# A change to a kernel

A Trainium2 kernel in raw Bass. Each change is traced through the code before it is run; then its result is given, and at the end why.

## The inputs

From the reference program:

~~~python
kernel_name = 'mk_xattn_ffn_d1_seqx_r4_45d182'
~~~

The reference program's inputs, by name, type and shape:

~~~text
x: float32 [32, 128, 256]
ctx_2048: float32 [32, 128, 512]
mask_BxS2_fk1: float32 [32, 128]
L0_xattn_W_src: float32 [512, 512]
L0_xattn_b_src: float32 [512]
L0_xattn_W_tgt: float32 [256, 256]
L0_xattn_b_tgt: float32 [256]
L0_xattn_W_out: float32 [256, 512]
L0_xattn_b_out: float32 [256]
L0_ffn_w1_w: float32 [1024, 256]
L0_ffn_w1_s: float32 [1024]
L0_ffn_w2_w: float32 [1024, 256]
L0_ffn_w2_s: float32 [1024]
L0_ffn_h1_w: float32 [1024, 1024]
L0_ffn_h1_s: float32 [1024]
L0_ffn_h2_w: float32 [1024, 1024]
L0_ffn_h2_s: float32 [1024]
L0_ffn_w3_w: float32 [256, 1024]
L0_ffn_w3_s: float32 [256]
~~~

## The kernel

This version passes the check below. Parts that the changes do not touch are left out, as marked.

~~~python
import numpy as np
import concourse.bass as bass
from concourse import mybir
from contextlib import ExitStack
F32, F32R, I32 = mybir.dt.float32, mybir.dt.float32r, mybir.dt.int32
U16, BF16 = mybir.dt.uint16, mybir.dt.bfloat16
ALU, ACT, AX = mybir.AluOpType, mybir.ActivationFunctionType, mybir.AxisListType
P = 128
B, D, DC, HID = 32, 256, 512, 1024
HEADS, DH = 8, 32
NB = 2
T = NB * P
TILES = B // NB
KD, KC, KH = D // P, DC // P, HID // P
ROWS = P // DH
SCALE = 1.0 / float(np.sqrt(DH))
EPS = 1e-5
CH = 1024
CHUNKS = 2 * KD + 2 * KH + KH * D // CH
EARLY = 2 * KD
WARM = 10
PAD = 8
MASKED = -3.0e38
# ... lines 24 to 30 stand in the diff
    gate_done=4, up_done=4, sil_ready=8, g_ready=8, mid_done=8, gelu_ready=16,
    hi_ready=12, h_ready=12, out_done=2, scaled=1, y_ready=2, stored=16,
)
def program(nc, x, ctxT, mask_row, mask_col, wsT, wvT, wtT, woT, b_cols, b_v, b_out, w1T, w2T, h1T, h2T,
            w3T, s_cols, s3, out):
    st = ExitStack()
    with st:
        def sb(name, shape, dt=F32):
            return st.enter_context(nc.sbuf_tensor(name, shape, dt))
# ... lines 40 to 48 left out
        WK, WV = sb("WK", [P, KC, D]), sb("WV", [P, KC, D])
        WQ, WO = sb("WQ", [P, KD, D]), sb("WO", [P, 2 * KD, D])
        bcols = sb("bcols", [P, 2 * KD])
        scols = sb("scols", [P, 4 * KH])
        bv_bc, bo_bc, s3_bc = sb("bv_bc", [P, D]), sb("bo_bc", [P, D]), sb("s3_bc", [P, D])
        ident = sb("ident", [P, P])
        neg_half = sb("neg_half", [P, NB])
        act_set = sb("act_set", [P, 1])
        low_bits, low_most, most = sb("low_bits", [P, CHUNKS]), sb("low_most", [P, 2]), sb("most", [1, 2])
        look_out = sb("look_out", [P, 2, CH], BF16)
        flag = sb("flag", [1, 2], I32)
        x_in, xb, cT = sb("x_in", [P, NB, D]), sb("xb", [P, NB, D]), sb("cT", [P, KC, T])
        mrow, mcol, mbias = sb("mrow", [P, T]), sb("mcol", [P, NB]), sb("mbias", [P, T])
# ... lines 62 to 65 left out
        xn, xnT, xnO = sb("xn", [P, NB, D]), sb("xnT", [P, KD, T]), sb("xnO", [P, KD, T])
        kT, qT = sb("kT", [P, KD, T]), sb("qT", [P, KD, T])
        vb, v = sb("vb", [P, NB, D]), sb("v", [P, NB, D])
# ... lines 69 to 83 left out
        cT_1 = tile1_home[:, 0:KC, :]
        x_in_1 = tile1_home[:, KC:KC + NB * D // T, :]
        mrow_1 = mrow_home[:, 0, :]
        def cT_of(a):
            return cT_1 if isinstance(a, int) and a == 1 else cT[:]
        def x_of(a):
            return x_in_1 if isinstance(a, int) and a == 1 else x_in[:]
        def mrow_of(a):
            return mrow_1 if isinstance(a, int) and a == 1 else mrow[:]
        F = [st.enter_context(nc.psum_tensor(f"F{i}", [P, 2, T], F32)) for i in range(2)]
        G = [st.enter_context(nc.psum_tensor(f"G{i}", [P, 2 * T], F32)) for i in range(2)]
# ... lines 95 to 103 stand in the diff
            return G[0][:].rearrange("p (h t) -> p h t", h=2), G[1][:].rearrange("p (h t) -> p h t", h=2)
        def sem(name):
            return st.enter_context(nc.semaphore(name))
# ... lines 107 to 109 left out
        ctx_loaded_1 = sem("ctx_loaded_1")
        mrow_loaded = sem("mrow_loaded")
        mrow_loaded_1 = sem("mrow_loaded_1")
        mcol_loaded = sem("mcol_loaded")
# ... lines 114 to 120 left out
        xt_done = sem("xt_done")
        k_done = sem("k_done")
        q_done = sem("q_done")
        v_done = sem("v_done")
        xnT_ready = sem("xnT_ready")
        xnO_ready = sem("xnO_ready")
        kT_ready = sem("kT_ready")
        qT_ready = sem("qT_ready")
        vb_ready = sem("vb_ready")
        v_ready = sem("v_ready")
        scores_done = sem("scores_done")
        masked = sem("masked")
# ... lines 133 to 136 left out
        probs_ready = sem("probs_ready")
        pt_done = sem("pt_done")
        ptA_ready = sem("ptA_ready")
        ptV_ready = sem("ptV_ready")
# ... lines 141 to 146 left out
        x1_ready = sem("x1_ready")
# ... lines 148 to 156 left out
        sil_ready = sem("sil_ready")
        g_ready = sem("g_ready")
# ... lines 159 to 161 left out
        h_ready = sem("h_ready")
# ... lines 163 to 166 left out
        consts_ready = sem("consts_ready")
        act_set_ready = sem("act_set_ready")
        wk_loaded = sem("wk_loaded")
        wq_loaded = sem("wq_loaded")
        wv_loaded = sem("wv_loaded")
        wo_loaded = sem("wo_loaded")
        bias_loaded = sem("bias_loaded")
        bv_loaded = sem("bv_loaded")
        bo_loaded = sem("bo_loaded")
        scales_loaded = sem("scales_loaded")
        s3_loaded = sem("s3_loaded")
        chunk_loaded = [sem(f"chunk_loaded{n}") for n in range(CHUNKS)]
        chunk_cast = sem("chunk_cast")
# ... lines 180 to 185 stand in the diff
        stats_seen = sem("stats_seen")
        def at(name, tile, k):
            value = tile * PER[name] + k
            return max(value, 0) if isinstance(value, int) else value
        big = ((w1T, W1_raw, W1), (w2T, W2_raw, W2), (h1T, H1_raw, H1), (h2T, H2_raw, H2), (w3T, W3_raw, W3))
# ... lines 191 to 198 stand in the diff
            else:
                engine.wait_ge(x_loaded, 16 if isinstance(a, int) and a == 0 else at("x_loaded", a - 1, 16))
        def wait_ctx(engine, a):
            if isinstance(a, int) and a == 1:
                engine.wait_ge(ctx_loaded_1, 16)
            else:
                engine.wait_ge(ctx_loaded, 16 if isinstance(a, int) and a == 0 else at("ctx_loaded", a - 1, 16))
        def wait_mrow(engine, a):
            if isinstance(a, int) and a == 1:
# ... lines 208 to 210 left out
        def low_halves(n):
            return chunks[n][1].bitcast(U16).rearrange("p k (m two) -> p (k m) two", two=2)[:, :, 0]
        block = st.enter_context(nc.Block())
        @block.sync
        def _(sp):
# ... lines 216 to 218 left out
            def load_mask_row(m):
                last = 0 if isinstance(m, int) and m == 2 else m - 1
# ... lines 221 to 244 left out
            def tile(f, a, m):
# ... lines 246 to 248 left out
                if a is not None:
                    turn_p(a, 0)
                    turn_p(a, 1)
                if m is not None:
# ... lines 253 to 255 left out
            def load_chunks(ns):
                for n in ns:
# ... lines 258 to 280 stand in the diff
            load_mask_row(2)
# ... lines 282 to 305 stand in the diff
                tile(i, i + 1, i + 3)
            tile(TILES - 3, TILES - 2, None)
# ... lines 308 to 312 left out
        def _(pe):
            mm = nc.tensor.matmul
# ... lines 315 to 370 stand in the diff
                                     kT[rows, c, j * P:(j + 1) * P], start=True, stop=True)
# ... lines 372 to 378 stand in the diff
                    ins.then_inc(pt_done, 1)
            def attend_0(j):
                pe.wait_ge(v_ready, at("v_ready", 0, 2))
                pe.wait_ge(ptA_ready, j + 1)
                pe.wait_ge(ptV_ready, j + 1)
                for c in range(KD):
                    for r in range(ROWS):
                        h = c * ROWS + r
                        ins = mm(tail_banks[j][r * DH:(r + 1) * DH, c * P:(c + 1) * P], v[:, j, h * DH:(h + 1) * DH],
                                 pr[j][:, r, c, :], start=True, stop=True)
                ins.then_inc(av_done, 1)
            def out_proj_x_0(j):
                pe.wait_ge(xnO_ready, at("xnO_ready", 0, 1))
                pe.wait_ge(wo_loaded, 16)
# ... lines 393 to 399 stand in the diff
                pe.wait_ge(upd_ready, at("upd_ready", 0, j + 1))
                for k in range(KD):
                    ins = mm(o_banks[j][:, 0:D], upd[:, j, k, :], WO[:, KD + k, :], start=False, stop=k == KD - 1)
                ins.then_inc(o_done, 1)
            def transpose_x2_0(j):
                pe.wait_ge(xn2_ready, at("xn2_ready", 0, j + 1))
                for c in range(KD):
                    ins = nc.tensor.transpose(tail_banks[j][:, c * P:(c + 1) * P], xn2[:, j, c * P:(c + 1) * P], ident[:])
                ins.then_inc(x2t_done, 1)
            def attend(a):
                pe.wait_ge(v_ready, at("v_ready", a, 2))
# ... lines 411 to 414 left out
                for j in range(NB):
                    pe.wait_ge(p_loaded[j], at("p_loaded", a - 1, 64))
                    for c in range(KD):
                        for r in range(ROWS):
                            h = c * ROWS + r
                            to = G[0][r * DH:(r + 1) * DH, (j * KD + c) * P:(j * KD + c + 1) * P]
                            ins = mm(to.rearrange("p (t b) -> p t b", t=ROWS), v[:, j, h * DH:(h + 1) * DH],
# ... lines 422 to 437 left out
            def transpose_x2(a):
                pe.wait_ge(xn2_ready, at("xn2_ready", a, 2))
                pe.wait_ge(upd_ready, at("upd_ready", a, 2))
                for j in range(NB):
                    for c in range(KD):
                        ins = nc.tensor.transpose(G[0][:, c * T + j * P:c * T + (j + 1) * P],
                                                  xn2[:, j, c * P:(c + 1) * P], ident[:])
                ins.then_inc(x2t_done, 2)
            def part_product(bank, W, k, cols, part, first, last, general):
                if general:
                    return mm(bank, W[1][:, k, cols], part[:, k, :].bitcast(F32), start=first, stop=last)
                return mm(bank, W[0][:, k, cols], part[:, k, :], start=first, stop=last)
            def ffn_group(bank, W, cols, hi, lo, general, ready=None):
                kk = W[0].shape[1]
                for k in range(kk):
                    if ready is not None:
                        ready(k)
                    part_product(bank, W, k, cols, hi, k == 0, False, general)
                    ins = part_product(bank, W, k, cols, lo, False, k == kk - 1, general)
                return ins
# ... lines 458 to 464 stand in the diff
                elif q > 1:
                    pe.wait_ge(sil_ready, at("sil_ready", f, 2 * q - 2))
                for h in range(2):
                    cols = slice((2 * q + h) * P, (2 * q + h + 1) * P)
                    ins = ffn_group(gate_bank[:, h, :], (W1, W1_raw), cols, x2h, x2l, general)
# ... lines 470 to 475 stand in the diff
                    pe.wait_ge(g_ready, at("g_ready", f, 2 * q - 2))
                for h in range(2):
                    cols = slice((2 * q + h) * P, (2 * q + h + 1) * P)
                    ins = ffn_group(up_bank[:, h, :], (W2, W2_raw), cols, x2h, x2l, general)
                ins.then_inc(up_done, 1)
            def middle(f, q, half, general):
                W, hi, lo = ((H1, H1_raw), hAh, hAl) if q < 8 else ((H2, H2_raw), hBh, hBl)
                if half == 0 and q in (4, 8) and isinstance(f, int) and f == 0:
                    pe.wait_ge(chunk_cast, EARLY + (q // 4) * KH)
                if half == 0 and q == 4:
                    pe.wait_ge(sil_ready, at("sil_ready", f, KH))
# ... lines 487 to 494 left out
                ins = ffn_group(F[q % 2][:, half, :], W, slice(m * P, (m + 1) * P), hi, lo, general, ready)
                if half:
                    ins.then_inc(mid_done, 1)
            def ffn_out(f, general):
                if isinstance(f, int) and f == 0:
                    pe.wait_ge(chunk_cast, CHUNKS)
                for j, ks in ((0, range(6)), (1, range(6)), (0, (6, 7)), (1, (6, 7))):
                    if ks[0] == 0:
                        pe.wait_ge(gelu_ready, at("gelu_ready", f, 14 + 2 * j))
                    for k in ks:
                        if j == 0 and k % 2 == 0:
                            pe.wait_ge(h_ready, at("h_ready", f, 8 + k // 2 + 1))
                        for q, h in enumerate((hAh, hAl)):
                            first, last = k == 0 and q == 0, k == KH - 1 and q == 1
                            lhsT = h[:, k, j * P:(j + 1) * P]
                            if general:
                                ins = mm(F[j][:, 0, :], lhsT.bitcast(F32), W3_raw[:, k, :], start=first, stop=last)
                            else:
                                ins = mm(F[j][:, 0, :], lhsT, W3[:, k, :], start=first, stop=last)
                    if ks[-1] == KH - 1:
                        ins.then_inc(out_done, 1)
            def gates_part(f, a, n, general):
                first = isinstance(f, int) and f == 0
                if a is not None and not first:
# ... lines 519 to 527 stand in the diff
                    project_k(n, 0)
                    project_k(n, 1)
                    project_q(n)
                    project_v(n)
            def middle_part(f, a, general):
                for q in range(4, 12):
                    for half in range(2):
                        if a is not None and (q, half) == (8, 0):
                            attend(a)
                            out_proj(a)
                        if a is not None and (q, half) == (10, 0):
                            transpose_x2(a)
                        middle(f, q, half, general)
                ffn_out(f, general)
# ... lines 542 to 558 stand in the diff
                with pe.Fori(1, TILES - 2) as i:
                    gates_part(i, i + 1, i + 2, general)
                    middle_part(i, i + 1, general)
                gates_part(TILES - 2, TILES - 1, None, general)
# ... lines 563 to 600 stand in the diff
                act.wait_ge(mid_done, at("mid_done", f, q - 3))
                for m in (0, 1):
                    col = KH + 2 * q + m
                    fn(g[:, q % 2, m, :], F[q % 2][:, m, :], ACT.Gelu,
                       scale=scols[:, col:col + 1]).then_inc(gelu_ready, 1)
            def copy_xnT(a):
# ... lines 607 to 613 stand in the diff
                fn(xnO[:], xnT[:], ACT.Copy).then_inc(xnO_ready, 1)
            def exps(a, j):
                act.wait_ge(negmax_ready, at("negmax_ready", a, j + 1))
                for r in range(ROWS):
                    for c in range(KD):
                        h = r * KD + c
                        ins = fn(pr[j][:, r, c, :], pr[j][:, r, c, :], ACT.Exp, bias=nmx[:, j, h:h + 1],
                                 scale=SCALE, accum_out=den[:, j, h:h + 1])
                ins.then_inc(exp_ready, 1)
            def scale_v(a):
                act.wait_ge(vb_ready, at("vb_ready", a, 1))
                act.wait_ge(mcol_loaded, at("mcol_loaded", a, 16))
                act.wait_ge(av_done, at("av_done", a - 1, 2))
                for j in range(NB):
                    fn(v[:, j, :], vb[:, j, :], ACT.Copy, scale=mcol[:, j:j + 1]).then_inc(v_ready, 1)
# ... lines 629 to 631 left out
            def copy_upd_0(j):
                act.wait_ge(av_done, at("av_done", 0, j + 1))
                fn(upd[:, j].rearrange("p c t -> p (c t)"), tail_banks[j][:, 0:KD * P], ACT.Copy).then_inc(upd_ready, 1)
# ... lines 635 to 642 left out
            def x2_hi(a):
                act.wait_ge(x2t_done, at("x2t_done", a, 2))
                act.wait_ge(up_done, at("up_done", a - 1, 4))
                fn(x2h[:].rearrange("p c t -> p (c t)"), G[0][:], ACT.Copy).then_inc(x2hi_ready, 2)
            def look(ns):
                for n in ns:
                    act.wait_ge(chunk_loaded[n], 16)
                    looked = on_act.index(n)
                    act.wait_ge(act_looked, max(looked - 1, 0))
                    fn(look_out[:, looked % 2, :], low_halves(n), ACT.Copy,
                       accum_out=low_bits[:, n:n + 1]).then_inc(act_looked, 1)
            def tile(f, a, n):
                first = isinstance(f, int) and f == 0
# ... lines 656 to 671 stand in the diff
                        copy_upd(a)
                        if n is not None:
                            scale_v(n)
                    if n is not None and q == 8:
                        keep_xnT(n)
                    if a is not None and q == 9:
                        x2_hi(a)
            act.wait_ge(consts_ready, 2)
# ... lines 680 to 698 stand in the diff
            tile(TILES - 2, TILES - 1, None)
            tile(TILES - 1, None, None)
        @block.vector
        def _(dve):
            V = nc.vector
            def keep_residual(f):
                dve.wait_ge(x1_ready, at("x1_ready", f, 2))
                dve.wait_ge(y_ready, at("y_ready", f - 1, 2))
                V.tensor_copy(res[:], x1[:]).then_inc(res_ready, 1)
            def ln1_stats(a):
# ... lines 709 to 713 left out
                for j in range(NB):
                    V.bn_aggr(mv1[:, j, :], st1[:, j, :]).then_inc(stats1, 1)
                dve.wait_ge(stats1, at("stats1", a, 4))
                V.tensor_scalar_add(ve1[:], mv1[:, :, 1], EPS).then_inc(veps1, 1)
            def ln1_apply(a):
                dve.wait_ge(rstd1, at("rstd1", a, 1))
                dve.wait_ge(xt_done, at("xt_done", a - 1, 1))
                for j in range(NB):
                    V.tensor_scalar(xn[:, j, :], x_of(a)[:, j, :], mv1[:, j, 0:1], rs1[:, j:j + 1],
                                        ALU.subtract, ALU.mult).then_inc(xn_ready, 1)
            def mask_bias(a):
# ... lines 725 to 733 stand in the diff
            def bias_mask_q(a):
                dve.wait_ge(q_done, at("q_done", a, 1))
# ... lines 736 to 742 stand in the diff
                dve.wait_ge(v_ready, at("v_ready", a - 1, 2))
# ... lines 744 to 749 stand in the diff
                dve.wait_ge(mask_bias_ready, at("mask_bias_ready", a, 1))
                bias = mbias[:, j * P:(j + 1) * P].unsqueeze(1).unsqueeze(1).broadcast_to([P, ROWS, KD, P])
                V.tensor_tensor(pr[j][:], S[:, :, j, :, :], bias, ALU.add).then_inc(masked, 1)
            def row_max(a, j):
                dve.wait_ge(masked, at("masked", a, j + 1))
                V.tensor_reduce(mx[:, j, :], pr[j][:].rearrange("p r c s -> p (r c) s"),
                                AX.X, ALU.max).then_inc(max_ready, 1)
                dve.wait_ge(max_ready, at("max_ready", a, j + 1))
                dve.wait_ge(exp_ready, at("exp_ready", a - 1, j + 1))
                V.tensor_scalar_mul(nmx[:, j, :], mx[:, j, :], -SCALE).then_inc(negmax_ready, 1)
# ... lines 760 to 818 left out
            def gate_times_up(f, q):
                _, up_bank = gate_banks(q)
                dve.wait_ge(up_done, at("up_done", f, q + 1))
                dve.wait_ge(h_ready, at("h_ready", f, max(q - 1, 0)))
                for p in (2 * q, 2 * q + 1):
                    dve.wait_ge(sil_ready, at("sil_ready", f, p + 1))
                    V.scalar_tensor_tensor(g[:, q % 2, p % 2, :], up_bank[:, p % 2, :], scols[:, KH + p:KH + p + 1],
                                               sil[:, p % 4, :], ALU.mult, ALU.mult).then_inc(g_ready, 1)
            def split(f, q):
                hi, lo = ((hAh, hAl), (hBh, hBl), (hAh, hAl))[q // 4]
                pair = slice(2 * (q % 4), 2 * (q % 4) + 2)
                if q < 4:
                    dve.wait_ge(g_ready, at("g_ready", f, 2 * q + 2))
                    dve.wait_ge(out_done, at("out_done", f - 1, 2))
                elif q < 8:
                    dve.wait_ge(gelu_ready, at("gelu_ready", f, 2 * (q - 4) + 2))
                    dve.wait_ge(mid_done, at("mid_done", f - 1, 8))
                    if q == 4 and isinstance(f, int) and f == 0:
                        dve.wait_ge(xb_ready, at("xb_ready", 1, 2))
                else:
                    dve.wait_ge(gelu_ready, at("gelu_ready", f, 2 * (q - 4) + 2))
                    dve.wait_ge(mid_done, at("mid_done", f, 4))
                V.tensor_copy(hi[:, pair, :], g[:, q % 2, :, :]).then_inc(hi_ready, 1)
                dve.wait_ge(hi_ready, at("hi_ready", f, q + 1))
                V.tensor_tensor(lo[:, pair, :], g[:, q % 2, :, :], hi[:, pair, :].bitcast(F32),
                                ALU.subtract).then_inc(h_ready, 1)
            def scale_out(f, j):
                dve.wait_ge(out_done, at("out_done", f, j + 1))
                dve.wait_ge(stored[j], at("stored", f - 1, 16))
                V.tensor_tensor(y[:, j, :], F[j][:, 0, :], s3_bc[:], ALU.mult).then_inc(scaled[j], 1)
            def add_residual(f, j):
                dve.wait_ge(scaled[j], at("scaled", f, 1))
                V.tensor_tensor(y[:, j, :], y[:, j, :], res[:, j, :], ALU.add).then_inc(y_ready, 1)
            def look(n):
                dve.wait_ge(chunk_loaded[n], 16)
                V.tensor_reduce(low_bits[:, n:n + 1], low_halves(n), AX.X, ALU.max).then_inc(dve_looked, 1)
# ... lines 855 to 911 stand in the diff
                    turn_blocks(a, 0)
                    normalise(a, 1)
                    turn_blocks(a, 1)
                for q in range(4, 8):
                    split(f, q)
                if a is not None:
                    residual_ln2_stats(a)
                    ln2_apply(a)
                split(f, 8)
                split(f, 9)
                if a is not None:
                    x2_lo(a)
                split(f, 10)
                if m is not None:
                    ln1_stats(m)
                    ln1_apply(m)
                split(f, 11)
# ... lines 929 to 931 left out
                add_residual(f, 1)
            ln1_stats(0)
# ... lines 934 to 965 stand in the diff
            with dve.Fori(1, TILES - 3) as i:
                tile(i, i + 1, i + 2, i + 3)
# ... lines 968 to 971 left out
        def _(pool):
            Gp = nc.gpsimd
            def inverse_std1(a):
                pool.wait_ge(veps1, at("veps1", a, 1))
                Gp.tensor_tensor(rs1[:], ve1[:], neg_half[:], ALU.pow).then_inc(rstd1, 1)
            def add_bias(a):
                wait_x(pool, a)
                pool.wait_ge(x1_ready, at("x1_ready", a - 1, 2))
                pool.wait_ge(bo_loaded, 16)
                for j in range(NB):
                    Gp.tensor_tensor(xb[:, j, :], x_of(a)[:, j, :], bo_bc[:], ALU.add).then_inc(xb_ready, 1)
            def inverse_std2(a):
                pool.wait_ge(veps2, at("veps2", a, 2))
                Gp.tensor_tensor(rs2[:], ve2[:], neg_half[:], ALU.pow).then_inc(rstd2, 2)
            def inverse_std2_0(j):
                pool.wait_ge(veps2, at("veps2", 0, j + 1))
                Gp.tensor_tensor(rs2[:, j:j + 1], ve2[:, j:j + 1], neg_half[:, 0:1], ALU.pow).then_inc(rstd2, 1)
# ... lines 989 to 997 stand in the diff
            def tile(a, n, m):
                inverse_std2(a)
                if n is not None:
# ... lines 1001 to 1029 stand in the diff
                tile(a, a + 1, a + 2)
            tile(TILES - 2, TILES - 1, None)
# ... lines 1032 to 1058 left out
    ins = [nc.dram_tensor(n, a.shape, mybir.dt.from_np(a.dtype), kind="ExternalInput").ap() for n, a in arrays.items()]
# ... lines 1060 to 1063 left out
~~~

## The check

Each version is built for the chip and then run in the instruction-level simulator with its race detector on. The run must end, and the outputs must be finite and agree with the reference within bounds. A version can fail by a data race, a semaphore race, a deadlock, NaN or inf, wrong values, a read of memory that it has not written, or a refusal by the build. The simulator fills memory that was never written with NaN and refuses most reads of bytes that still belong to an earlier tile.

## Change 1, to the kernel above

~~~diff
--- before.py
+++ after.py
@@ -24,7 +24,7 @@
 PER = dict(
     x_loaded=16, ctx_loaded=16, mrow_loaded=16, mcol_loaded=16,
     xn_ready=2, mask_bias_ready=1, stats1=4, veps1=1, rstd1=1, xb_ready=2, res_ready=1,
-    xt_done=1, k_done=1, q_done=1, v_done=1, xnT_ready=1, xnO_ready=1, kT_ready=2, qT_ready=2, vb_ready=1, v_ready=2,
+    xt_done=1, k_done=2, q_done=1, v_done=1, xnT_ready=1, xnO_ready=1, kT_ready=2, qT_ready=2, vb_ready=1, v_ready=2,
     scores_done=1, masked=2, max_ready=2, negmax_ready=2, exp_ready=2, recip=2, probs_ready=2,
     pb_ready=2, p_written=16, p_loaded=64, av_done=2, upd_ready=2,
     o_done=2, x1_ready=2, stats2=4, veps2=2, rstd2=2, xn2_ready=2, x2t_done=2, x2hi_ready=2, x2_ready=2,
@@ -95,9 +95,17 @@
         S = st.enter_context(nc.psum_tensor("S", [P, ROWS, NB, KD, P], F32))
         def s_bank(r):
             return S[:, r].rearrange("p j c s -> p (j c s)")
-        p_banks = [[F[c][:].rearrange("p h t -> p (h t)") for c in range(KD)], [s_bank(0), s_bank(1)]]
+        def f_bank(i):
+            return F[i][:].rearrange("p h t -> p (h t)")
+        p_banks = [[s_bank(0), s_bank(1)], [f_bank(0), f_bank(1)]]
         tail_banks = [s_bank(2), s_bank(3)]
-        o_banks = [G[0], G[1]]
+        o_banks = [G[0][:], s_bank(0)]
+        def xt_bank(a):
+            return f_bank(0) if isinstance(a, int) and a == 1 else G[0][:]
+        def q_bank(a):
+            return f_bank(1) if isinstance(a, int) and a == 1 else G[0][:]
+        def v_bank(a):
+            return f_bank(0) if isinstance(a, int) and a == 0 else G[1][:]
         def gate_banks(q):
             if q % 2:
                 return F[0][:], F[1][:]
@@ -180,6 +188,8 @@
         raw_loaded = sem("raw_loaded")
         act_looked = sem("act_looked")
         dve_looked = sem("dve_looked")
+        pool_looked = sem("pool_looked")
+        bv_masked = sem("bv_masked")
         counted = sem("counted")
         low_summed = sem("low_summed")
         flag_ready = sem("flag_ready")
@@ -191,8 +201,9 @@
         chunks = [(src[:, k:k + CH // W.shape[2], :], raw[:, k:k + CH // W.shape[2], :], W[:, k:k + CH // W.shape[2], :])
                   for src, raw, W in big for k in range(0, W.shape[1], CH // W.shape[2])]
         assert len(chunks) == CHUNKS
-        on_act = [0, 1, 2, 4, 5, 6, 8, 9, 10, 12, 13, 14, 15, 16]
-        on_dve = [3, 7, 11, 17, 18, 19, 20, 21]
+        on_act = [0, 1, 2, 3, 4, 5, 8, 9, 10, 11, 12, 13, 14, 15, 16]
+        on_dve = [6, 7, 17, 18, 20]
+        on_pool = [19, 21]
         def wait_x(engine, a):
             if isinstance(a, int) and a == 1:
                 engine.wait_ge(x_loaded_1, 16)
@@ -258,23 +269,23 @@
                     src, raw, _ = chunks[n]
                     sp.dma_start(raw, src).then_inc(chunk_loaded[n], 16)
             sp.dma_start(x_in[:], x[0]).then_inc(x_loaded, 16)
+            sp.dma_start(WQ[:], wtT).then_inc(wq_loaded, 16)
             sp.dma_start(cT[:], ctxT[0]).then_inc(ctx_loaded, 16)
             sp.dma_start(WK[:], wsT).then_inc(wk_loaded, 16)
             sp.dma_start(mrow[:], mask_row[0:1].broadcast_to([P, T])).then_inc(mrow_loaded, 16)
             sp.dma_start(bcols[:], b_cols).then_inc(bias_loaded, 16)
-            sp.dma_start(WQ[:], wtT).then_inc(wq_loaded, 16)
+            load_chunks(range(EARLY))
             sp.dma_start(WV[:], wvT).then_inc(wv_loaded, 16)
-            load_chunks(range(EARLY))
             sp.dma_start(bv_bc[:], b_v.broadcast_to([P, D])).then_inc(bv_loaded, 16)
             sp.dma_start(mcol[:], mask_col[0]).then_inc(mcol_loaded, 16)
+            sp.dma_start(cT_1.rearrange("p k t -> p (k t)"), ctxT[1]).then_inc(ctx_loaded_1, 16)
             sp.dma_start(x_in_1, x[1]).then_inc(x_loaded_1, 16)
-            sp.dma_start(cT_1.rearrange("p k t -> p (k t)"), ctxT[1]).then_inc(ctx_loaded_1, 16)
+            sp.dma_start(WO[:], woT).then_inc(wo_loaded, 16)
             sp.dma_start(bo_bc[:], b_out.broadcast_to([P, D])).then_inc(bo_loaded, 16)
-            sp.dma_start(WO[:], woT).then_inc(wo_loaded, 16)
             sp.dma_start(mrow_1, mask_row[1:2].broadcast_to([P, T])).then_inc(mrow_loaded_1, 16)
             load_chunks(range(EARLY, EARLY + 4))
+            sp.dma_start(scols[:], s_cols).then_inc(scales_loaded, 16)
             load_x(2)
-            sp.dma_start(scols[:], s_cols).then_inc(scales_loaded, 16)
             load_chunks(range(EARLY + 4, EARLY + KH))
             sp.wait_ge(v_done, at("v_done", 0, 1))
             sp.dma_start(cT[:], ctxT[2]).then_inc(ctx_loaded, 16)
@@ -282,24 +293,24 @@
             load_chunks(range(EARLY + KH, CHUNKS))
             sp.dma_start(s3_bc[:], s3.broadcast_to([P, D])).then_inc(s3_loaded, 16)
             sp.wait_ge(flag_ready, 1)
-            early_low_bits = sp.value_load(flag[0:1, 0:1], min_val=0, max_val=1)
-            with sp.If(early_low_bits):
+            early_exact = sp.value_load(flag[0:1, 0:1], min_val=0, max_val=1)
+            with sp.If(early_exact):
+                sp.sem_inc(raw_loaded, 32)
+            with sp.Else():
                 sp.wait_ge(chunk_cast, EARLY)
                 for src, raw, _ in big[:2]:
                     sp.dma_start(raw[:], src).then_inc(raw_loaded, 16)
-            with sp.Else():
-                sp.sem_inc(raw_loaded, 32)
             load_mask_col(1)
             sp.wait_ge(flag_ready, 2)
-            has_low_bits = sp.value_load(flag[0:1, 1:2], min_val=0, max_val=1)
-            with sp.If(has_low_bits):
+            all_exact = sp.value_load(flag[0:1, 1:2], min_val=0, max_val=1)
+            with sp.If(all_exact):
+                sp.sem_inc(raw_loaded, 80)
+            with sp.Else():
                 sp.wait_ge(chunk_cast, CHUNKS)
                 sp.wait_ge(up_done, at("up_done", 0, 4))
                 sp.wait_ge(raw_loaded, 32)
                 for src, raw, _ in big:
                     sp.dma_start(raw[:], src).then_inc(raw_loaded, 16)
-            with sp.Else():
-                sp.sem_inc(raw_loaded, 80)
             load_mask_col(2)
             tile(0, 1, 3)
             with sp.Fori(1, TILES - 3) as i:
@@ -315,56 +326,57 @@
             def transposes_x(a):
                 pe.wait_ge(xn_ready, at("xn_ready", a, 2))
                 if isinstance(a, int) and a == 1:
-                    pe.wait_ge(x1_ready, at("x1_ready", 0, 1))
+                    pe.wait_ge(ptA_ready, 2)
                 elif not isinstance(a, int) or a > 1:
-                    pe.wait_ge(sil_ready, at("sil_ready", a - 2, KH))
+                    pe.wait_ge(sil_ready, at("sil_ready", a - 2, KH - 2))
                 for j in range(NB):
                     for c in range(KD):
-                        ins = nc.tensor.transpose(G[0][:, c * T + j * P:c * T + (j + 1) * P],
+                        ins = nc.tensor.transpose(xt_bank(a)[:, c * T + j * P:c * T + (j + 1) * P],
                                                   xn[:, j, c * P:(c + 1) * P], ident[:])
                 ins.then_inc(xt_done, 1)
             def project_k(a, c):
                 pe.wait_ge(wk_loaded, 16)
                 wait_ctx(pe, a)
                 if isinstance(a, int) and a == 1:
-                    pe.wait_ge(x1_ready, at("x1_ready", 0, 2))
+                    pe.wait_ge(kT_ready, at("kT_ready", 0, 2))
                 elif not isinstance(a, int) or a > 1:
-                    pe.wait_ge(g_ready, at("g_ready", a - 2, KH))
+                    pe.wait_ge(g_ready, at("g_ready", a - 2, KH - 2))
                     if isinstance(a, int) and a == 2:
                         pe.wait_ge(vb_ready, at("vb_ready", 1, 1))
                 for k in range(KC):
                     ins = mm(G[1][:, c * T:(c + 1) * T], WK[:, k, c * P:(c + 1) * P], cT_of(a)[:, k, :],
                              start=k == 0, stop=k == KC - 1)
-                if c == KD - 1:
-                    ins.then_inc(k_done, 1)
+                ins.then_inc(k_done, 1)
             def project_q(a):
                 pe.wait_ge(xnT_ready, at("xnT_ready", a, 1))
                 pe.wait_ge(wq_loaded, 16)
                 if isinstance(a, int) and a == 1:
-                    pe.wait_ge(sil_ready, at("sil_ready", 0, KH))
+                    pe.wait_ge(ptV_ready, 2)
                 for c in range(KD):
                     for k in range(KD):
-                        ins = mm(G[0][:, c * T:(c + 1) * T], WQ[:, k, c * P:(c + 1) * P], xnT[:, k, :],
+                        ins = mm(q_bank(a)[:, c * T:(c + 1) * T], WQ[:, k, c * P:(c + 1) * P], xnT[:, k, :],
                                  start=k == 0, stop=k == KD - 1)
                 ins.then_inc(q_done, 1)
             def project_v(a):
                 pe.wait_ge(wv_loaded, 16)
-                pe.wait_ge(kT_ready, at("kT_ready", a, 2))
+                wait_ctx(pe, a)
+                if not isinstance(a, int) or a > 0:
+                    pe.wait_ge(kT_ready, at("kT_ready", a, 2))
                 if isinstance(a, int) and a == 1:
-                    pe.wait_ge(g_ready, at("g_ready", 0, KH))
+                    pe.wait_ge(g_ready, at("g_ready", 0, KH - 2))
                 for j in range(NB):
                     for k in range(KC):
-                        ins = mm(G[1][:, j * D:(j + 1) * D], cT_of(a)[:, k, j * P:(j + 1) * P], WV[:, k, :],
+                        ins = mm(v_bank(a)[:, j * D:(j + 1) * D], cT_of(a)[:, k, j * P:(j + 1) * P], WV[:, k, :],
                                  start=k == 0, stop=k == KC - 1)
                 ins.then_inc(v_done, 1)
             def scores(a):
-                pe.wait_ge(kT_ready, at("kT_ready", a, 2))
                 pe.wait_ge(qT_ready, at("qT_ready", a, 2))
                 pe.wait_ge(masked, at("masked", a - 1, 2))
                 if isinstance(a, int) and a == 1:
                     pe.wait_ge(x2_ready, at("x2_ready", 0, 2))
-                for j in range(NB):
-                    for c in range(KD):
+                for c in range(KD):
+                    pe.wait_ge(kT_ready, at("kT_ready", a, c + 1))
+                    for j in range(NB):
                         for r in range(ROWS):
                             rows = slice(r * DH, (r + 1) * DH)
                             ins = mm(S[:, r, j, c, :], qT[rows, c, j * P:(j + 1) * P],
@@ -372,7 +384,10 @@
                 ins.then_inc(scores_done, 1)
             def transpose_p_0(j):
                 pe.wait_ge(probs_ready, at("probs_ready", 0, j + 1))
-                pe.wait_ge(masked, at("masked", 0, 2))
+                if j == 0:
+                    pe.wait_ge(masked, at("masked", 0, 2))
+                else:
+                    pe.wait_ge(v_ready, at("v_ready", 0, 2))
                 for c in range(KD):
                     for r in range(ROWS):
                         ins = nc.tensor.transpose(p_banks[j][c][:, r * P:(r + 1) * P], pr[j][:, r, c, :], ident[:])
@@ -393,7 +408,7 @@
                 if j == 0:
                     pe.wait_ge(qT_ready, at("qT_ready", 0, 2))
                 else:
-                    pe.wait_ge(vb_ready, at("vb_ready", 0, 1))
+                    pe.wait_ge(ptA_ready, 1)
                 for k in range(KD):
                     mm(o_banks[j][:, 0:D], xnO[:, k, j * P:(j + 1) * P], WO[:, k, :], start=k == 0, stop=False)
             def out_proj_u_0(j):
@@ -458,7 +473,7 @@
             def gate_up(f, q, general):
                 gate_bank, up_bank = gate_banks(q)
                 pe.wait_ge(x2_ready, at("x2_ready", f, 2))
-                if q == 0 and isinstance(f, int) and f == 0:
+                if q == 1 and isinstance(f, int) and f == 0:
                     pe.wait_ge(xnT_ready, at("xnT_ready", 1, 1))
                 elif q == 1:
                     pe.wait_ge(scaled[0], at("scaled", f - 1, 1))
@@ -470,6 +485,8 @@
                 ins.then_inc(gate_done, 1)
                 if q == 0 and isinstance(f, int) and f == 0:
                     pe.wait_ge(kT_ready, at("kT_ready", 1, 2))
+                elif q == 1 and isinstance(f, int) and f == 0:
+                    pe.wait_ge(qT_ready, at("qT_ready", 1, 2))
                 elif q == 1:
                     pe.wait_ge(scaled[1], at("scaled", f - 1, 1))
                 elif q > 1:
@@ -519,9 +536,9 @@
                     scores(a)
                 for q in range(4):
                     gate_up(f, q, general)
+                    if first and q == 0:
+                        scores(1)
                 if first:
-                    project_q(1)
-                    scores(1)
                     project_v(1)
                 if n is not None:
                     transposes_x(n)
@@ -542,17 +559,17 @@
             def first_gates(general):
                 transpose_p_0(0)
                 out_proj_x_0(0)
+                attend_0(0)
                 out_proj_x_0(1)
                 transpose_p_0(1)
-                attend_0(0)
+                out_proj_u_0(0)
                 attend_0(1)
-                out_proj_u_0(0)
                 out_proj_u_0(1)
                 transposes_x(1)
-                project_k(1, 0)
+                project_k(1, 1)
                 transpose_x2_0(0)
                 transpose_x2_0(1)
-                project_k(1, 1)
+                project_q(1)
                 gates_part(0, 1, 2, general)
             def tiles(general):
                 middle_part(0, 1, general)
@@ -563,38 +580,44 @@
                 middle_part(TILES - 2, TILES - 1, general)
                 gates_part(TILES - 1, None, None, general)
                 middle_part(TILES - 1, None, general)
-            pe.wait_ge(consts_ready, 3)
+            pe.wait_ge(consts_ready, 4)
             for _ in range(WARM):
                 mm(F[0][:, 0, 0:P], ident[:], ident[:], start=True, stop=True)
+            transposes_x(0)
+            project_q(0)
             project_k(0, 0)
-            transposes_x(0)
             project_k(0, 1)
-            project_q(0)
             scores(0)
             project_v(0)
+            project_k(1, 0)
             pe.wait_ge(flag_ready, 1)
-            early_low_bits = pe.value_load(flag[0:1, 0:1], min_val=0, max_val=1)
-            with pe.If(early_low_bits):
+            early_exact = pe.value_load(flag[0:1, 0:1], min_val=0, max_val=1)
+            with pe.If(early_exact):
+                pe.wait_ge(chunk_cast, EARLY)
+                first_gates(False)
+                pe.wait_ge(flag_ready, 2)
+                all_exact = pe.value_load(flag[0:1, 1:2], min_val=0, max_val=1)
+                with pe.If(all_exact):
+                    tiles(False)
+                with pe.Else():
+                    pe.wait_ge(raw_loaded, 112)
+                    tiles(True)
+            with pe.Else():
                 pe.wait_ge(raw_loaded, 32)
                 first_gates(True)
-            with pe.Else():
-                pe.wait_ge(chunk_cast, EARLY)
-                first_gates(False)
-            pe.wait_ge(flag_ready, 2)
-            has_low_bits = pe.value_load(flag[0:1, 1:2], min_val=0, max_val=1)
-            with pe.If(has_low_bits):
                 pe.wait_ge(raw_loaded, 112)
                 tiles(True)
-            with pe.Else():
-                tiles(False)
         @block.scalar
         def _(act):
             fn = nc.scalar.activation
             def silu(f, q):
                 gate_bank, _ = gate_banks(q)
                 for p in (2 * q, 2 * q + 1):
-                    act.wait_ge(g_ready, at("g_ready", f, max(p - 3, 0)))
+                    if not isinstance(f, int):
+                        act.wait_ge(g_ready, at("g_ready", f, max(p - 3, 0)))
                     act.wait_ge(gate_done, at("gate_done", f, q + 1))
+                    if isinstance(f, int) and (f or p > 3):
+                        act.wait_ge(g_ready, at("g_ready", f, max(p - 3, 0)))
                     fn(sil[:, p % 4, :], gate_bank[:, p % 2, :], ACT.Silu, scale=scols[:, p:p + 1]).then_inc(sil_ready, 1)
             def gelu(f, q):
                 act.wait_ge(h_ready, at("h_ready", f, q - 1))
@@ -607,7 +630,7 @@
                 act.wait_ge(xt_done, at("xt_done", a, 1))
                 act.wait_ge(q_done, at("q_done", a - 1, 1))
                 act.wait_ge(xnO_ready, at("xnO_ready", a - 1, 1))
-                fn(xnT[:].rearrange("p c t -> p (c t)"), G[0][:], ACT.Copy).then_inc(xnT_ready, 1)
+                fn(xnT[:].rearrange("p c t -> p (c t)"), xt_bank(a), ACT.Copy).then_inc(xnT_ready, 1)
             def keep_xnT(a):
                 act.wait_ge(xnT_ready, at("xnT_ready", a, 1))
                 act.wait_ge(o_done, at("o_done", a - 1, 2))
@@ -656,16 +679,18 @@
                 for q in range(4):
                     silu(f, q)
                     if first:
-                        look(on_act[6 + 2 * q:8 + 2 * q])
-                if not first and n is not None:
+                        look(on_act[6 + q:7 + q])
+                if first:
+                    look(on_act[10:12])
+                if n is not None:
                     copy_xnT(n)
+                if first:
+                    look(on_act[12:15])
                 if a is not None:
                     exps(a, 0)
                     exps(a, 1)
                 if first:
                     scale_v(1)
-                    keep_xnT(1)
-                    copy_xnT(2)
                 for q in range(4, 12):
                     gelu(f, q)
                     if a is not None and q == 7:
@@ -680,19 +705,20 @@
             fn(act_set[:], neg_half[:, 0:1], ACT.Exp).then_inc(act_set_ready, 1)
             copy_xnT(0)
             keep_xnT(0)
-            look(on_act[:3])
+            look(on_act[:4])
             exps(0, 0)
             exps(0, 1)
             copy_pT_0(0)
-            scale_v(0)
+            copy_upd_0(0)
             copy_pT_0(1)
-            copy_upd_0(0)
             copy_upd_0(1)
-            look(on_act[3:6])
+            look(on_act[4:5])
             copy_xnT(1)
+            keep_xnT(1)
+            act.wait_ge(scales_loaded, 16)
             x2_hi_0(0)
             x2_hi_0(1)
-            act.wait_ge(scales_loaded, 16)
+            look(on_act[5:6])
             tile(0, 1, 2)
             with act.Fori(1, TILES - 2) as i:
                 tile(i, i + 1, i + 2)
@@ -725,9 +751,9 @@
                 wait_mrow(dve, a)
                 V.tensor_scalar(mbias[:], mrow_of(a), 0.0, MASKED, ALU.is_equal, ALU.mult).then_inc(mask_bias_ready, 1)
             def bias_mask_k(a):
-                dve.wait_ge(k_done, at("k_done", a, 1))
                 wait_mrow(dve, a)
                 dve.wait_ge(scores_done, at("scores_done", a - 1, 1))
+                dve.wait_ge(k_done, at("k_done", a, 2))
                 for c in range(KD):
                     V.scalar_tensor_tensor(kT[:, c, :], G[1][:, c * T:(c + 1) * T], bcols[:, c:c + 1],
                                            mrow_of(a), ALU.add, ALU.mult).then_inc(kT_ready, 1)
@@ -736,7 +762,7 @@
                 wait_mrow(dve, a)
                 dve.wait_ge(scores_done, at("scores_done", a - 1, 1))
                 for c in range(KD):
-                    V.scalar_tensor_tensor(qT[:, c, :], G[0][:, c * T:(c + 1) * T], bcols[:, KD + c:KD + c + 1],
+                    V.scalar_tensor_tensor(qT[:, c, :], q_bank(a)[:, c * T:(c + 1) * T], bcols[:, KD + c:KD + c + 1],
                                            mrow_of(a), ALU.add, ALU.mult).then_inc(qT_ready, 1)
             def bias_v(a):
                 dve.wait_ge(v_done, at("v_done", a, 1))
@@ -744,6 +770,13 @@
                 dve.wait_ge(bv_loaded, 16)
                 V.tensor_tensor(vb[:], G[1][:].rearrange("p (j n) -> p j n", j=NB),
                                     bv_bc[:].unsqueeze(1).broadcast_to([P, NB, D]), ALU.add).then_inc(vb_ready, 1)
+            def bias_v_0():
+                dve.wait_ge(v_done, at("v_done", 0, 1))
+                dve.wait_ge(bv_masked, 1)
+                dve.wait_ge(vb_ready, at("vb_ready", 0, 1))
+                for j in range(NB):
+                    V.scalar_tensor_tensor(v[:, j, :], v_bank(0)[:, j * D:(j + 1) * D], mcol[:, j:j + 1], vb[:, j, :],
+                                           ALU.mult, ALU.add).then_inc(v_ready, 1)
             def mask_scores(a, j):
                 dve.wait_ge(scores_done, at("scores_done", a, 1))
                 dve.wait_ge(av_done, at("av_done", a - 1, 2))
@@ -855,57 +888,53 @@
             def count_low_bits(i, last):
                 dve.wait_ge(act_looked, sum(n < last for n in on_act))
                 dve.wait_ge(dve_looked, sum(n < last for n in on_dve))
+                dve.wait_ge(pool_looked, sum(n < last for n in on_pool))
                 V.tensor_reduce(low_most[:, i:i + 1], low_bits[:, 0:last], AX.X, ALU.max).then_inc(counted, 1)
             def raise_flag(i):
                 dve.wait_ge(low_summed, i + 1)
-                V.tensor_scalar_min(flag[:, i:i + 1], most[:, i:i + 1], 1.0).then_inc(flag_ready, 1)
+                V.tensor_scalar(flag[:, i:i + 1], most[:, i:i + 1], 0.0, 1.0, ALU.is_equal, ALU.mult).then_inc(flag_ready, 1)
             def tile(f, a, n, m):
                 first = isinstance(f, int) and f == 0
                 keep_residual(f)
                 if a is not None and not first:
                     mask_scores(a, 0)
+                gate_times_up(f, 0)
+                if first:
+                    mask_scores(1, 0)
+                split(f, 0)
                 if first:
                     ln1_stats(2)
-                gate_times_up(f, 0)
-                split(f, 0)
                 gate_times_up(f, 1)
                 split(f, 1)
                 gate_times_up(f, 2)
-                if a is not None and not first:
+                if a is not None:
                     row_max(a, 0)
                 if first:
                     ln1_apply(2)
-                    look(17)
                 gate_times_up(f, 3)
                 split(f, 2)
-                if first:
-                    look(18)
                 split(f, 3)
                 if first:
-                    look(19)
-                    bias_mask_q(1)
-                    mask_scores(1, 0)
-                    row_max(1, 0)
+                    bias_v(1)
                 if a is not None:
                     mask_scores(a, 1)
                 if first:
                     row_max(1, 1)
-                    bias_v(1)
-                    for c in on_dve[6:]:
+                    for c in on_dve[2:]:
                         look(c)
                 if n is not None:
                     bias_mask_k(n)
                 if a is not None and not first:
                     row_max(a, 1)
+                if first:
+                    count_low_bits(1, CHUNKS)
                 if n is not None:
                     mask_bias(n)
                     bias_mask_q(n)
                 if first:
-                    count_low_bits(1, CHUNKS)
+                    raise_flag(1)
                 if a is not None:
                     normalise(a, 0)
-                if first:
-                    raise_flag(1)
                 if n is not None:
                     bias_v(n)
                 if a is not None:
@@ -934,32 +963,32 @@
             ln1_apply(0)
             mask_bias(0)
             dve.wait_ge(bias_loaded, 16)
+            bias_mask_q(0)
             bias_mask_k(0)
-            bias_mask_q(0)
             mask_scores(0, 0)
             row_max(0, 0)
+            count_low_bits(0, EARLY)
             mask_scores(0, 1)
+            raise_flag(0)
             row_max(0, 1)
-            look(3)
-            count_low_bits(0, EARLY)
-            bias_v(0)
-            raise_flag(0)
             normalise(0, 0)
+            bias_v_0()
             copy_pT_0(0)
             normalise(0, 1)
             ln1_stats(1)
             copy_pT_0(1)
             ln1_apply(1)
-            look(7)
             residual_ln2_stats_0(0)
             residual_ln2_stats_0(1)
-            mask_bias(1)
             ln2_apply_0(0)
             ln2_apply_0(1)
-            look(11)
             x2_lo_0(0)
             x2_lo_0(1)
             bias_mask_k(1)
+            look(on_dve[0])
+            bias_mask_q(1)
+            mask_bias(1)
+            look(on_dve[1])
             dve.wait_ge(scales_loaded, 16)
             dve.wait_ge(s3_loaded, 16)
             tile(0, 1, 2, 3)
@@ -989,9 +1018,17 @@
             def sum_low_bits(i):
                 pool.wait_ge(counted, i + 1)
                 Gp.tensor_reduce(most[:, i:i + 1], low_most[:, i:i + 1], AX.C, ALU.max).then_inc(low_summed, 1)
+            def mask_bv():
+                pool.wait_ge(bv_loaded, 16)
+                pool.wait_ge(mcol_loaded, 16)
+                Gp.tensor_scalar(vb[:, 0, :], bv_bc[:], mcol[:, 0:1], None, ALU.mult).then_inc(bv_masked, 1)
+                Gp.tensor_scalar(vb[:, 1, :], bv_bc[:], mcol[:, 1:2], None, ALU.mult).then_inc(vb_ready, 1)
+            def look(n):
+                pool.wait_ge(chunk_loaded[n], 16)
+                Gp.tensor_reduce(low_bits[0:1, n:n + 1], low_halves(n), AX.XYZWC, ALU.max).then_inc(pool_looked, 1)
             def cast(n):
                 _, raw, W = chunks[n]
-                for ns, looked in ((on_act, act_looked), (on_dve, dve_looked)):
+                for ns, looked in ((on_act, act_looked), (on_dve, dve_looked), (on_pool, pool_looked)):
                     if n in ns:
                         pool.wait_ge(looked, ns.index(n) + 1)
                 Gp.tensor_copy(W, raw).then_inc(chunk_cast, 1)
@@ -1001,29 +1038,33 @@
                     add_bias(n)
                 if m is not None:
                     inverse_std1(m)
+            pool.memset(neg_half[:], -0.5).then_inc(consts_ready, 1)
+            pool.memset(low_bits[:], 0.0).then_inc(consts_ready, 1)
             pool.memset(ident[:], 0.0).then_inc(consts_ready, 1)
-            pool.memset(neg_half[:], -0.5).then_inc(consts_ready, 1)
-            pool.wait_ge(consts_ready, 2)
+            pool.wait_ge(consts_ready, 3)
             pool.affine_select(out=ident[:], in_=ident[:], compare_op=ALU.not_equal, fill=1.0, base=0,
                                pattern=[[-1, P]], channel_multiplier=1).then_inc(consts_ready, 1)
             inverse_std1(0)
             for n in range(EARLY):
                 cast(n)
             sum_low_bits(0)
+            mask_bv()
+            pool.wait_ge(probs_ready, at("probs_ready", 0, 1))
             add_bias(0)
             inverse_std1(1)
             inverse_std2_0(0)
             inverse_std2_0(1)
-            for n in range(EARLY, EARLY + 4):
+            inverse_std1(2)
+            for n in on_pool:
+                look(n)
+            pool.wait_ge(h_ready, at("h_ready", 0, 3))
+            for n in range(EARLY, EARLY + 6):
                 cast(n)
-            inverse_std1(2)
-            for n in range(EARLY + 4, EARLY + KH):
+            sum_low_bits(1)
+            for n in range(EARLY + 6, EARLY + KH):
                 cast(n)
             add_bias(1)
-            for n in range(EARLY + KH, CHUNKS - 2):
-                cast(n)
-            sum_low_bits(1)
-            for n in range(CHUNKS - 2, CHUNKS):
+            for n in range(EARLY + KH, CHUNKS):
                 cast(n)
             tile(1, 2, 3)
             with pool.Fori(2, TILES - 2) as a:
~~~

### Trace

1. The hunks, in order.
- `PER`: `k_done` goes from 1 to 2.
- Banks: `p_banks` becomes S0,S1 then F0,F1; `o_banks` becomes G0,S0; new `xt_bank`, `q_bank`, `v_bank`.
- New semaphores `pool_looked`, `bv_masked`. Looks are redistributed (ACT 15, DVE 5, Pool 2).
- SP: load order; the flag polarity is inverted.
- PE: `transposes_x`, `project_k/q/v`, `scores`, `transpose_p_0`, `out_proj_x_0`, `gate_up`, `gates_part`, `first_gates`, start and nesting.
- ACT: `silu` wait order, `copy_xnT` source, look slices, prologue order; `scale_v(0)` goes.
- DVE: `bias_mask_k`, `q_bank`, `bias_v_0`, counting, flag, order.
- Pool: memset of `low_bits`, `mask_bv`, `look`, cast order, `consts_ready` 3 then 4.

2. Sizes: KD=2, KC=4, KH=8, T=256, CHUNKS=4+16+2=22, EARLY=4. F0, F1, G0, G1 are one 2 KiB bank each; S is four banks by `r`.

3. `k_done`. Both `project_k(a, 0)` and `project_k(a, 1)` now increment, so tile 0 ends at 2 and tile 1 at 4. The DVE waits `at("k_done", a, 2)`, giving 2, 4, 6. Consistent.

4. Constants. Pool issues memsets of `neg_half`, `low_bits`, `ident`, waits 3, then `affine_select` makes 4; PE waits 4. ACT still has `act.wait_ge(consts_ready, 2)`. Does 2 cover what ACT touches? It reads `neg_half` (first) and writes `low_bits` columns (second). The Trainium skill's tensor-engine page calls each GPSIMD core strict FIFO, and an increment needs all eight cores, so 2 implies the first two memsets. DVE's first `low_bits` access follows `rstd1`, issued on Pool after its wait for 3. Closed.

5. PE prologue. `transposes_x(0)` writes G0; `project_q(0)` waits `xnT_ready` 1, so ACT has read G0. `project_k(0, *)` fills G1. `scores(0)` waits `qT_ready` 2 and `kT_ready` c+1, and row tile r still writes bank r only. `project_v(0)` writes F0, used only by the warm matmuls on the same engine. `project_k(1, 0)` rewrites G1 after `kT_ready` 2, so `bias_mask_k(0)` is finished there. Its group is complete before `project_k(1, 1)` clears the bank's bits, and data survives that clear, as the PSUM page of the Trainium skill states.

6. `first_gates`, bank by bank.
- `transpose_p_0(0)` to S0,S1 after `masked` 2: both score reads are done.
- `out_proj_x_0(0)` to G0 after `qT_ready` 2.
- `attend_0(0)` to S2 after `ptA_ready` 1 and `ptV_ready` 1.
- `out_proj_x_0(1)` to S0: is the probability copy out of S0 done? PE has already waited both copies in `attend_0(0)`, and waits `ptA_ready` 1 again.
- `transpose_p_0(1)` to F0,F1 after `v_ready` 2: `bias_v_0` has read F0.
- `out_proj_u_0(0)` and `(1)` accumulate in G0 and S0. Between each x part and u part no `start=True` matmul hits the same bank: S2, S3, F0, F1 are the others. The partial sums stand.

7. Tile 1's early part. `transposes_x(1)` to F0 and `project_q(1)` to F1 follow both p copies (`attend_0(1)` waits 2 and 2). `transpose_x2_0` reuses S2,S3 after `upd_ready` 2. `gate_up(0, 0)` writes G0 after `x2_ready` 2, which lies behind the residual read of G0 on the DVE, and G1 after `kT_ready(1, 2)`=4. `scores(1)` overwrites S0..S3: S0 was read by the residual and S2,S3 by the x2 copies, all before `x2_ready` 2. `gate_up(0, 1)` takes F0 after `xnT_ready` 2 and F1 after `qT_ready` 4. Every old reader has a wait.

8. Relaxed waits KH-2 = 6. Even gate quarters use G0,G1; q=2 is the last, p=4,5, so `sil_ready` 6 ends G0's reads and `g_ready` 6 ends G1's. `project_v(1)` goes to G1 after 6; `project_k(2)` also waits `vb_ready(1)`=2. In the loop, `a` is not an int, so the helpers return G0, G0, G1 and the same argument holds per tile.

9. `v` of tile 0. `mask_bv` waits `bv_loaded` and `mcol_loaded`, writes both halves of `vb`, and raises `bv_masked` and `vb_ready`. `bias_v_0` waits both plus `v_done` and computes V·m + b·m, the same as (V+b)·m. `vb_ready` is raised by Pool and then DVE, ordered by that wait; `v_ready` by DVE twice and then by ACT, whose `scale_v(1)` waits `av_done` 2, behind PE's wait for `v_ready` 2. Does the reload of `mcol` wait for the new reader? `load_mask_col` is left out; it stays undecided, though a wait on `v_ready` would cover both readers.

10. Looks. ACT slices [:4], [4:5], [5:6], four singles 6..9, [10:12], [12:15] cover indices 0..14 in order, so `on_act.index(n)` matches `act_looked`. DVE does 6, 7, then 17, 18, 20. Pool does 19, 21 into partition 0, the rest being zero from the memset; `count_low_bits(1, CHUNKS)` waits 15, 5, 2. Whether `AX.XYZWC` on a U16 view is accepted by the builder is not shown; the skill does give GPSIMD cross-partition reduction.

11. Flag. `is_equal 0` times 1 gives 1 for exact; SP and PE branches are both swapped. PE in the early-inexact branch skips flag 2 and waits `raw_loaded` 112. The later count includes the early columns, so SP then takes its own DMA branch: 32+80=112. The exact branch needs no raw data.

12. Deadlock search. Pool: `add_bias(0)` waits `probs_ready` 1, which needs `raise_flag(0)`, whose Pool sum is earlier in Pool's order. `inverse_std1(2)` needs `ln1_stats(2)`, after `split(0, 0)`; that needs `scores(1)` for `mask_scores(1, 0)`, behind only `gate_up(0, 0)`. Pool's `h_ready` 3 is `split(0, 2)`, after `ln1_apply(2)`, served already. `sum_low_bits(1)` needs all looks; none waits on a cast beyond the first four. DVE reaches the count after `bias_mask_k(2)`, for which PE needs `transposes_x(2)` and `vb_ready` 2, both earlier. `project_q(2)` needs ACT `copy_xnT(2)`, placed before `exps(1, 0)`; `keep_xnT(1)` already ran with `o_done` 2. `split(0, 4)` needs `add_bias(1)`, behind `sum_low_bits(1)`, with `count_low_bits(1, CHUNKS)` ahead of that split. No cycle.

13. `silu`. For f=0, p≤3 the dropped wait was at 0; for p=4 it is 1. For f an int above 0 it is only reordered.

14. Homes of `cT_1` and `mrow_1` are in left-out lines. Reads of `mrow_1` move earlier on the DVE, and `project_v(1)` still precedes `bias_v(1)`, ahead of `split(0, 4)`. Nothing printed breaks.

15. Weighing: no count, bank or order failed. The riskiest new access is `out_proj_x_0(1)` into S0, closed by `pe.wait_ge(ptA_ready, 1)` and the waits of `attend_0(0)`. The residue is the unseen `load_mask_col` and the Pool reduction's legality. Forecast: it should pass.

Verdict before the run: it passes the check (chance of passing: 82 in 100).

### Result

The version passed the check. It also gave the right result on a Trainium2 chip.

## Why change 1 passed

A near version failed with a data race:

~~~text
PsumBankConflict: PSUM bank conflict (core 0): DVE READ(G1) and the earlier PE WRITE(G1) both use PSUM bank 3, partitions 0-31, and nothing orders them: the earlier instruction is PE instruction #26 and engine DVE is only synchronized with PE instructions through #22.
Prior Instruction I-331 :  PE Matmult out=[dt.float32@G1_set+256:[[512, 128], [1, 256]]] in=[dt.float32@cT_set+768:[[1024, 128], [1, 256]], dt.float32@WK_set+896:[[1024, 128], [1, 128]]] start_tensor_calc=False stop_tensor_calc=True tile_size=(128, 128) tile_position=(0, 0)  update:S[k_done]++1
[cut]
~~~

From that version to this one (the hunks that bear on the fault; 4 others are left out):

~~~diff
--- before.py
+++ after.py
@@ -754,6 +754,6 @@
                 wait_mrow(dve, a)
                 dve.wait_ge(scores_done, at("scores_done", a - 1, 1))
+                dve.wait_ge(k_done, at("k_done", a, 2))
                 for c in range(KD):
-                    dve.wait_ge(k_done, at("k_done", a, c + 1))
                     V.scalar_tensor_tensor(kT[:, c, :], G[1][:, c * T:(c + 1) * T], bcols[:, c:c + 1],
                                            mrow_of(a), ALU.add, ALU.mult).then_inc(kT_ready, 1)
~~~

The place that could break is the per-half count of `k_done`. `project_k(0, 0)` and `project_k(0, 1)` fill two column halves of G1, one 2 KiB bank, and each now increments. The new version waits `dve.wait_ge(k_done, at("k_done", a, 2))` before the loop of `bias_mask_k`, so the DVE reads G1 only when both halves are written.

The near version waited `at("k_done", a, c + 1)` inside the loop, so the DVE could begin on half 0 while PE still wrote half 1. Its message names this: DVE READ(G1) against a PE Matmult to `G1_set+256`, which updates `k_done`. The operand `WK_set+896` is 3*256+128, so k=3, c=1. The matmuls fit tile 0: 10 warm, 4 transposes, 4 of `project_q`, 4 of the first half make 22; the second half ends at #26. The DVE was synchronised through #22.

The rule stands in the Trainium skill's PSUM page and in the message: two engines may not access one bank and quadrant at once, disjoint columns included. The kernel before the change incremented only under `if c == KD - 1`, so its single count already meant both halves.

The trace in hindsight. The forecast was right, but the deciding risk was not closed by its reason. Step 3 checked `k_done` as a count ("2, 4, 6. Consistent") and never asked why the DVE must wait for 2 before reading half 0. Step 2 held the needed fact, one bank each, and step 5, which says only that `project_k(0, *)` fills G1, weighed the sharing of that bank for `project_k(1, 0)` alone.

Step 14 is false in "Reads of `mrow_1` move earlier": of three, `bias_mask_q(1)` does, `mask_bias(1)` moves later, and `bias_mask_k(1)` still follows `x2_lo_0(1)`.

The pass settles for the simulator the doubts on the Pool reduction in step 10 and `load_mask_col` in step 9. Steps 7, 9 and 14 rested partly on left-out lines.

To carry over. When a matmul result's completion count is split into parts that share a PSUM bank and quadrant, check that a reader on another engine waits for the last of those writes, not only for the columns it reads, unless the later write itself waits for that reader.
